# A change to a kernel

A Trainium2 kernel in raw Bass for eight cores. Each change is traced through the code before it is run; then its result is given, and at the end why.

## The inputs

From the reference program:

~~~python
kernel_name = 'mk_seq_postln_d1_jaxref_1024_6555d8'
def setup_inputs(seed: int = 0):
    np.random.seed(seed)
    _w = jnp.asarray
    def _L0_attn_setup():
        import jax, jax.numpy as jnp
        import numpy as np
        B, S, D, H = (2, 2048, 1024, 16)
        HD = D // H
        key = jax.random.key(seed)
        k1, k2, k3 = jax.random.split(key, 3)
        x = jax.random.normal(k1, (B, S, D), dtype=jnp.float32)
        c_attn_kernel = 0.02 * jax.random.normal(k2, (3 * D, D), dtype=jnp.float32)
        c_attn_bias = jnp.zeros((3 * D,), dtype=jnp.float32)
        c_proj_kernel = 0.02 * jax.random.normal(k3, (D, D), dtype=jnp.float32)
        c_proj_bias = jnp.zeros((D,), dtype=jnp.float32)
        return {'hidden_states': x, 'c_attn_kernel': c_attn_kernel, 'c_attn_bias': c_attn_bias, 'c_proj_kernel': c_proj_kernel, 'c_proj_bias': c_proj_bias}
    _L0_attn_in = _L0_attn_setup()
    def _L0_ffn_setup():
        import jax, jax.numpy as jnp
        import numpy as np
        N_EMBD = 1024
        N_STATE = 4096
        key = jax.random.key(seed)
        k_x, k_w1, k_b1, k_w2, k_b2 = jax.random.split(key, 5)
        x = jax.random.normal(k_x, (4, 2048, N_EMBD), dtype=jnp.float32)
        w1 = jax.random.normal(k_w1, (N_EMBD, N_STATE), dtype=jnp.float32) * (1.0 / np.sqrt(N_EMBD))
        b1 = jax.random.normal(k_b1, (N_STATE,), dtype=jnp.float32) * 0.02
        w2 = jax.random.normal(k_w2, (N_STATE, N_EMBD), dtype=jnp.float32) * (1.0 / np.sqrt(N_STATE))
        b2 = jax.random.normal(k_b2, (N_EMBD,), dtype=jnp.float32) * 0.02
        return {'x': x, 'w1': w1, 'b1': b1, 'w2': w2, 'b2': b2}
    _L0_ffn_in = _L0_ffn_setup()
    _d = {
        "L0_attn_hidden_states": _L0_attn_in["hidden_states"],
        "L0_attn_c_attn_kernel": _L0_attn_in["c_attn_kernel"],
        "L0_attn_c_attn_bias": _L0_attn_in["c_attn_bias"],
        "L0_attn_c_proj_kernel": _L0_attn_in["c_proj_kernel"],
        "L0_attn_c_proj_bias": _L0_attn_in["c_proj_bias"],
        "L0_ffn_w1": _L0_ffn_in["w1"],
        "L0_ffn_b1": _L0_ffn_in["b1"],
        "L0_ffn_w2": _L0_ffn_in["w2"],
        "L0_ffn_b2": _L0_ffn_in["b2"],
    }
    _x0 = _d["L0_attn_hidden_states"]
    _d["L0_attn_hidden_states"] = jax.random.normal(jax.random.fold_in(jax.random.key(seed), 1), (8, 4096, 1024), dtype=_x0.dtype)
    del _x0
    return _d
~~~

## The kernel

This version passes the check below.

~~~python
import numpy as np
import ml_dtypes
from collections import deque
import concourse.bass as bass
import concourse.mybir as mybir
from concourse.bass_utils import run_bass_kernel_spmd
F32 = mybir.dt.float32
BF16 = mybir.dt.bfloat16
AF = mybir.ActivationFunctionType
ALU = mybir.AluOpType
AX = mybir.AxisListType
S = 4096
D = 1024
FF = 4096
NPAIR = 8
NG = 8
QB = 512
NKT = 32
TB = 256
NP = 7
NB = S // TB
EPS = 1e-5
HB = 2 * S + 32 * 260
class Lane:
    def __init__(self, nc, eng, name):
        self.eng = eng
        self.sem = nc.alloc_semaphore("s_" + name)
        self.count = 0
        self.items = []
        self.fuse = name in ("act", "dve")
    def put(self, emit, *after, mark=True):
        if mark:
            self.count += 1
        self.items.append((emit, after, (self.sem, 1) if mark else None))
        return (self.sem, self.count) if mark else None
    def dma(self, slot, out, in_, *after):
        slot.value += 16
        self.items.append(
            (lambda e=self.eng: e.dma_start(out=out, in_=in_), after, (slot.sem, 16))
        )
        return (slot.sem, slot.value)
    def run(self):
        seen = {}
        for emit, after, inc in self.items:
            waits = {}
            for tok in after:
                if tok is None:
                    continue
                sem, val = tok
                if seen.get(sem, 0) >= val:
                    continue
                waits[sem] = max(waits.get(sem, 0), val)
            for sem, val in waits.items():
                seen[sem] = val
            todo = list(waits.items())
            held = todo.pop() if (todo and self.fuse) else None
            for sem, val in todo:
                self.eng.wait_ge(sem, val)
            done = emit()
            first, last = done if isinstance(done, tuple) else (done, done)
            if held is not None:
                first.wait_op(held[0], held[1], "sem-ge")
            if inc is not None:
                last.then_inc(inc[0], inc[1])
class Slot:
    def __init__(self, nc, name):
        self.sem = nc.alloc_semaphore("d_" + name)
        self.value = 0
def build_nc():
    nc = bass.Bass("TRN2", target_bir_lowering=False)
    def din(name, shape):
        return nc.dram_tensor(name, shape, F32, kind="ExternalInput").ap()
    x_d = din("x", [S, D])
    xb_d = din("xb", [NG, 128, 8 * QB])
    wqk_d = din("wqk", [NPAIR, 128, 2048])
    wv_d = din("wv", [4, 128, 2048])
    wp_d = din("wp", [D, D])
    w1_d = din("w1", [D, FF])
    w2_d = din("w2", [FF, D])
    bqk_d = din("bqk", [128, 16])
    bv_d = din("bv", [1, D])
    bp_d = din("bp", [1, D])
    b1_d = din("b1", [128, 32])
    b2_d = din("b2", [1, D])
    out_d = nc.dram_tensor("out", [S, D], F32, kind="ExternalOutput").ap()
    attn_d = nc.dram_tensor("attn_s", [128, NPAIR, S], BF16, kind="Internal").ap()
    idb_d = nc.inline_tensor(np.eye(128, dtype=np.float32).astype(ml_dtypes.bfloat16), "idb")
    tri = (np.arange(128)[None, :] >= np.arange(128)[:, None]).astype(np.float32)
    tri_d = nc.inline_tensor(tri.astype(ml_dtypes.bfloat16), "tri")
    def sb(name, cols, dt, parts=128):
        return nc.alloc_sbuf_tensor(name, [parts, cols], dt).ap()
    idb = sb("idb_s", 128, BF16)
    tri_s = sb("tri_s", 128, BF16)
    ones = sb("ones", 128, BF16)
    bqk = sb("bqk_s", 16, F32)
    b1 = sb("b1_s", 32, F32)
    stat = sb("stat", 512, F32)
    cb = sb("cb", 64, F32)
    lnst = sb("lnst", 256, F32)
    cexp = sb("cexp", 4, F32)
    rden = sb("rden", 16, F32)
    bvb = sb("bvb", D, F32)
    wpT = sb("wpT", 8 * 1024, BF16)
    bigA = sb("xT", 8 * S, BF16)
    bigB = sb("qkv", 2 * HB, BF16)
    bigC = sb("work", 27 * 1024, BF16)
    xT = bigA
    w1 = bigA
    q2 = [bigB[:, HB * i : HB * i + S] for i in range(2)]
    k2 = [bigB[:, HB * i + S : HB * i + 2 * S] for i in range(2)]
    va = [bigB[:, HB * i + 2 * S : HB * i + HB] for i in range(2)]
    w2 = [bigB[:, HB * (k // 16) + 1024 * (k % 16) : HB * (k // 16) + 1024 * (k % 16) + 1024]
          for k in range(32)]
    c_at = [0]
    def cut(cols, dt=BF16):
        n = cols * (2 if dt == F32 else 1)
        a = bigC[:, c_at[0] : c_at[0] + n]
        c_at[0] += n
        assert c_at[0] <= 27 * 1024, c_at[0]
        return a.bitcast(F32) if dt == F32 else a
    wqk = [cut(2048) for _ in range(2)]
    wv = [cut(2048) for _ in range(2)]
    pbuf = [cut(1024) for _ in range(NP)]
    attN = [cut(512) for _ in range(2)]
    attC = [cut(512) for _ in range(4)]
    sq = [cut(512) for _ in range(2)]
    work_end = c_at[0]
    c_at[0] = 0
    xbuf = [cut(2048, F32)]
    x2b = cut(2048)
    x2T = [cut(2048)]
    atb = [None, cut(2048)]
    x2T.append(cut(2048))
    xbuf.append(cut(2048, F32))
    c_at[0] = work_end
    atb[0] = cut(2048)
    b2b = cut(D, F32)
    xbuf.insert(1, cut(2048, F32))
    hbuf = [sq[i // 2][:, TB * (i % 2) : TB * (i % 2) + TB] for i in range(4)]
    bpb = bvb
    PS = nc.alloc_psum_tensor("ps", [128, 4096], F32).ap()
    def bank(i):
        return PS[:, 512 * i : 512 * i + 512]
    pe = Lane(nc, nc.tensor, "pe")
    act = Lane(nc, nc.scalar, "act")
    dve = Lane(nc, nc.vector, "dve")
    pool = Lane(nc, nc.gpsimd, "pool")
    sp = Lane(nc, nc.sync, "sp")
    t, v, sc, gp = nc.tensor, nc.vector, nc.scalar, nc.gpsimd
    slots = {}
    def slot(name):
        if name not in slots:
            slots[name] = Slot(nc, name)
        return slots[name]
    ld_x = [None] * NG
    ld_qk = {}
    ld_v = {}
    xTv = xT.rearrange("p (f g c) -> p f g c", f=8, g=NG)
    pool.dma(slot("wqk0"), wqk[0][:, 0:1024], wqk_d[0][:, 0:1024])
    first_x = []
    for f in range(0, 8, 2):
        first_x += [pool.dma(slot(f"x0_{f}"), xTv[:, f : f + 2, 0, :],
                             xb_d[0][:, QB * f : QB * f + 2 * QB].rearrange("p (f c) -> p f c", f=2)), None]
        if f == 2:
            ld_qk[0] = pool.dma(slot("wqk0b"), wqk[0][:, 1024:2048], wqk_d[0][:, 1024:2048])
    ld_q0 = (slots["wqk0"].sem, 16)
    ld_x[0] = first_x[6]
    ld_v[0] = pool.dma(slot("wv0"), wv[0], wv_d[0])
    for g in range(1, NG):
        ld_x[g] = pool.dma(slot(f"x{g}"), xTv[:, :, g, :],
                           xb_d[g].rearrange("p (f c) -> p f c", f=8))
        if g == 1:
            ld_qk[1] = pool.dma(slot("wqk1"), wqk[1], wqk_d[1])
    ld_v[1] = pool.dma(slot("wv1"), wv[1], wv_d[1])
    ld_wp = pool.dma(slot("wp"), wpT.rearrange("p (k c) -> p k c", k=8),
                     wp_d.rearrange("(k p) c -> p k c", p=128))
    ld_bqk = sp.dma(slot("bqk"), bqk, bqk_d, first_x[0])
    ld_tri = sp.dma(slot("tri"), tri_s, tri_d.ap())
    ld_bv = sp.dma(slot("bv"), bvb, bv_d.broadcast_to([128, D]), first_x[4])
    ld_idb = sp.dma(slot("idb"), idb, idb_d.ap())
    ld_b1 = sp.dma(slot("b1"), b1, b1_d)
    t_ones = dve.put(lambda: v.memset(ones, 1.0))
    t_va = [dve.put(lambda i=i: v.memset(
        va[i].rearrange("p (a c) -> p a c", c=65)[:, :, 64:65], 1.0)) for i in range(2)]
    t_cexp = dve.put(lambda: v.memset(cexp, -0.5))
    t_warm = dve.put(lambda: v.memset(sq[0], 0.0))
    def warm():
        for _ in range(30):
            r = t.matmul(bank(6), ones, sq[0], start=True, stop=True)
        return r
    pe.put(warm, t_warm, t_ones)
    gb_free = [None, None]
    gb_next = [0]
    gb_open = [False, False]
    def gbank(opens=False):
        i = gb_next[0]
        if gb_open[i]:
            i = 1 - i
        gb_next[0] = 1 - i
        gb_open[i] = opens
        return i
    t_qk = {}
    t_cb = {}
    t_v = {}
    wqk_done = {}
    wv_done = {}
    q2_done = {}
    va_done = {}
    sq_free = [None, None]
    sq_next = [0]
    t_rd = {}
    t_kmn = {}
    def qk_steps(p, qi, g):
        st = {}
        w = wqk[p % 2]
        def step(fc):
            def go():
                if fc == 0:
                    st["b"] = gbank(True)
                b = st["b"]
                last = fc == 7
                gb_open[b] = not last
                tok = pe.put(
                    lambda: t.matmul(
                        bank(4 + b),
                        w[:, 1024 * qi + 128 * fc : 1024 * qi + 128 * fc + 128],
                        xT[:, S * fc + QB * g : S * fc + QB * g + QB],
                        start=fc == 0, stop=last),
                    *((gb_free[b], ld_q0 if (p, qi) == (0, 0) else ld_qk[p], ld_x[g] if g else None)
                      if fc == 0 else ()),
                    *((first_x[fc],) if g == 0 else ()), mark=last)
                if last:
                    dst = (q2 if qi == 0 else k2)[p % 2][:, QB * g : QB * g + QB]
                    ev = dve.put(
                        lambda: v.tensor_scalar(
                            dst, bank(4 + b), bqk[:, 8 * qi + p : 8 * qi + p + 1], None, ALU.add),
                        tok, ld_bqk, q2_done.get(p - 2))
                    gb_free[b] = ev
                    t_qk[p, qi, g] = ev
                    wqk_done[p] = tok
            return go
        return [(1.0, step(fc)) for fc in range(8)]
    def norm_steps(p, qi, g):
        def square():
            i = sq_next[0]
            sq_next[0] = 1 - i
            src = (q2 if qi == 0 else k2)[p % 2][:, QB * g : QB * g + QB]
            tsq = dve.put(lambda: v.tensor_mul(sq[i], src, src), t_qk[p, qi, g], sq_free[i])
            st["i"], st["t"] = i, tsq
        def summed():
            i, b = st["i"], gbank()
            tok = pe.put(lambda: t.matmul(bank(4 + b), ones, sq[i], start=True, stop=True),
                         st["t"], t_ones, gb_free[b])
            sq_free[i] = tok
            c = 16 * p + 8 * qi + g
            ev = dve.put(lambda: v.reduce_max(stat[:, c : c + 1], bank(4 + b), axis=AX.X), tok)
            gb_free[b] = ev
            t_rd[p, qi, g] = ev
        st = {}
        return square, summed
    def bound(p, g):
        kc = 16 * p + 8 + g
        qc = 16 * p + g
        m = 128 + 8 * p + g
        if g == 0:
            t_kmn[p, g] = dve.put(
                lambda: v.tensor_scalar_mul(stat[:, m : m + 1], stat[:, kc : kc + 1], -0.0625),
                t_rd[p, 1, g])
        else:
            t_kmn[p, g] = dve.put(
                lambda: v.scalar_tensor_tensor(
                    stat[:, m : m + 1], stat[:, kc : kc + 1], -0.0625, stat[:, m - 1 : m],
                    ALU.mult, ALU.min),
                t_rd[p, 1, g], t_kmn[p, g - 1])
        t_cb[p, g] = dve.put(
            lambda: v.scalar_tensor_tensor(
                cb[:, 8 * p + g : 8 * p + g + 1], stat[:, qc : qc + 1], -0.0625,
                stat[:, m : m + 1], ALU.mult, ALU.add),
            t_kmn[p, g], t_rd[p, 0, g])
    def qk_block(p, g):
        sq0, sm0 = norm_steps(p, 0, g)
        sq1, sm1 = norm_steps(p, 1, g)
        def fin():
            sm1()
            bound(p, g)
        out = qk_steps(p, 0, g)
        out.append((0.0, sq0))
        kst = qk_steps(p, 1, g)
        out += kst[:6]
        out.append((1.0, sm0))
        out += kst[6:]
        out.append((0.0, sq1))
        return out, [(1.0, fin)]
    def v_steps(vp, a):
        st = {}
        w = wv[vp % 2]
        def step(h):
            def go():
                if h == 0:
                    st["b"] = gbank(True)
                b = st["b"]
                gb_open[b] = h < 3
                tok = None
                for fc in (2 * h, 2 * h + 1):
                    last = fc == 7
                    tok = pe.put(
                        lambda fc=fc, last=last: t.matmul(
                            bank(4 + b)[:, 0:256],
                            xT[:, S * fc + 128 * a : S * fc + 128 * a + 128],
                            w[:, 256 * fc : 256 * fc + 256],
                            start=fc == 0, stop=last),
                        *((gb_free[b], ld_v[vp], ld_x[a // 4]) if fc == 0 else ()), mark=last)
                if h == 3:
                    ev = dve.put(
                        lambda: v.tensor_tensor(
                            va[vp % 2].rearrange("p (a h c) -> p a h c", a=NKT, h=4)[:, a, :, 0:64],
                            bank(4 + b)[:, 0:256].rearrange("p (h c) -> p h c", h=4),
                            bvb[:, 256 * vp : 256 * vp + 256].rearrange("p (h c) -> p h c", h=4),
                            ALU.add),
                        tok, ld_bv, va_done.get(vp - 2))
                    gb_free[b] = ev
                    t_v[vp, a] = ev
                    wv_done[vp] = tok
            return go
        return [(1.0, step(h)) for h in range(4)]
    def joined(blocks):
        out, tail = [], []
        for work, nxt in blocks:
            out += work[:4] + tail + work[4:]
            tail = nxt
        return out + tail
    def qkv0(g):
        work, tail = qk_block(0, g)
        for a in range(4 * g, 4 * g + 4):
            vs = v_steps(0, a)
            if a == 4 * g:
                vs = vs[:2] + tail + vs[2:]
            work += vs
        return work
    def next_steps(p):
        out = []
        if p + 1 < NPAIR:
            out += joined([qk_block(p + 1, g) for g in range(NG)])
        tiles = {1: (1, 0, 32), 2: (2, 0, 16), 3: (2, 16, 32), 4: (3, 0, 16), 5: (3, 16, 32)}
        if p in tiles:
            vp, lo, hi = tiles[p]
            vs = [s for a in range(lo, hi) for s in v_steps(vp, a)]
            out = vs + out
        return out
    units = [(p, g, j) for p in range(NPAIR) for g in range(NG) for j in range(4 * g + 4)]
    NU = len(units)
    t_st = {}
    t_ex = {}
    t_pv = {}
    uev_tok = [None, None]
    pool_last = [None]
    attC_free = [None] * 4
    t_attn = {}
    def first_col(g, j):
        return max(0, 128 * (j - 4 * g))
    def put_scores(i):
        p, g, j = units[i]
        c0 = first_col(g, j)
        u = i % 2
        def go():
            a = b = None
            for h in range(2):
                b = t.matmul(
                    PS[:, 1024 * u + 512 * h + c0 : 1024 * u + 512 * h + 512],
                    k2[p % 2][64 * h : 64 * h + 64, 128 * j : 128 * j + 128],
                    q2[p % 2][64 * h : 64 * h + 64, QB * g + c0 : QB * g + QB],
                    start=True, stop=True)
                a = a or b
            return a, b
        t_st[i] = pe.put(go, t_ex.get(i - 2), t_qk[p, 0, g], t_qk[p, 1, g])
    def put_exp(i):
        p, g, j = units[i]
        c0 = first_col(g, j)
        u = i % 2
        pb = pbuf[i % NP].rearrange("p (h c) -> p h c", h=2)[:, :, c0:]
        ps = PS[:, 1024 * u : 1024 * u + 1024].rearrange("p (h c) -> p h c", h=2)[:, :, c0:]
        tok = act.put(
            lambda: sc.activation(pb, ps, AF.Exp, bias=cb[:, 8 * p + g : 8 * p + g + 1], scale=0.125),
            t_cb[p, g], t_pv.get(i - NP), t_st[i])
        t_ex[i] = tok
        if j < 4 * g:
            return tok
        def mask():
            a = b = None
            for h in range(2):
                q = pbuf[i % NP][:, 512 * h + c0 : 512 * h + c0 + 128]
                b = v.tensor_tensor(q, q, tri_s, ALU.mult)
                a = a or b
            return a, b
        return dve.put(mask, tok, ld_tri)
    t_p = {}
    turns = deque()
    attN_free = [None] * 2
    def put_values(i):
        p, g, j = units[i]
        last = j == 4 * g + 3
        w = va[(p // 2) % 2]
        def go():
            r = a = None
            for h in range(2):
                o = 260 * j + 65 * (2 * (p % 2) + h)
                for c in range(max(0, j - 4 * g), 4):
                    r = t.matmul(bank(6 + h)[:, 65 * c : 65 * c + 65],
                                 pbuf[i % NP][:, 512 * h + 128 * c : 512 * h + 128 * c + 128],
                                 w[:, o : o + 65], start=j == 0 and c == 0, stop=j == 4 * g + c,
                                 skip_group_check=True)
                    a = a or r
            return a, r
        t_pv[i] = pe.put(go, t_p[i], t_v[p // 2, j], *((uev_tok[0], *t_va) if j == 0 else ()))
        if last:
            q2_done[p] = va_done[p // 2] = t_pv[i]
            divide(p, g, t_pv[i])
            turns.append((i, p, g))
    def divide(p, g, tok):
        n = (NG * p + g) % 2
        acc = PS[:, 3072:4096].rearrange("p (h c) -> p h c", h=2)[:, :, 0:260].rearrange(
            "p h (q e) -> p h q e", q=4)
        r = rden[:, 8 * n : 8 * n + 8].rearrange("p (h q o) -> p h q o", h=2, q=4)
        rc = dve.put(lambda: v.reciprocal(r, acc[:, :, :, 64:65]), tok)
        uev_tok[0] = dve.put(
            lambda: v.tensor_tensor(attN[n].rearrange("p (q h e) -> p h q e", q=4, h=2),
                                    acc[:, :, :, 0:64], r.broadcast_to([128, 2, 4, 64]), ALU.mult),
            rc, attN_free[n])
    def turn_block(p, g):
        k = NG * p + g
        u = gbank()
        pb = bank(4 + u).bitcast(BF16)
        done = uev_tok[0]
        def go():
            r = a = None
            for c in range(4):
                r = t.transpose(pb[:, 128 * c : 128 * c + 128], attN[k % 2][:, 128 * c : 128 * c + 128], idb)
                a = a or r
            return a, r
        attN_free[k % 2] = tok = pe.put(go, done, gb_free[u], ld_idb)
        gb_free[u] = ev = dve.put(lambda: v.tensor_copy(attC[k % 4], pb[:, 0:512]), tok, attC_free[k % 4])
        t_attn[p, g] = attC_free[k % 4] = sp.dma(
            slot(f"at{k % 4}"), attn_d[:, p, QB * g : QB * g + QB], attC[k % 4], ev)
    ld_w1 = []
    ld_w2 = []
    def load_w1():
        for f in range(8):
            ld_w1.append(pool.dma(
                slot(f"w1_{f}"), w1[:, FF * f : FF * f + FF], w1_d[128 * f : 128 * f + 128, :],
                wqk_done[NPAIR - 1], wv_done[3], ld_w1[f - 2] if f > 1 else None))
    def load_w2(lo, hi, *after):
        for c in range(lo, hi):
            ld_w2.append(pool.dma(
                slot(f"w2_{c}"), bigB[:, HB * (c // 8) + 2048 * (c % 8) : HB * (c // 8) + 2048 * (c % 8) + 2048]
                .rearrange("p (k c) -> p k c", k=2),
                w2_d[256 * c : 256 * c + 256, :].rearrange("(k p) c -> p k c", p=128),
                (ld_w1 + ld_w2)[-3], *after))
    ld_vec = {}
    block_mem = [None, (), ()]
    t_x = {}
    t_at = {}
    st_out = {}
    t_atfree = {}
    t_xT = {}
    x2T_free = {}
    def load_x(b):
        n = b % 3
        if b == 0:
            ld_vec["bp"] = sp.dma(slot("bp"), bpb, bp_d.broadcast_to([128, D]), t_v[3, NKT - 1])
            ld_vec["b2"] = sp.dma(slot("b2"), b2b, b2_d.broadcast_to([128, D]), va_done[2])
            block_mem[0] = (wqk_done[NPAIR - 1], wqk_done[NPAIR - 2], wv_done[2], wv_done[3])
        t_x[b] = sp.dma(slot(f"xr{n}"), xbuf[n].rearrange("p (c f) -> p c f", c=2),
                        x_d[TB * b : TB * b + TB, :].rearrange("(c p) f -> p c f", p=128),
                        st_out.get(b - 3), *(block_mem[n] if b < 3 else ()))
    def load_at(b):
        t_at[b] = sp.dma(slot(f"ar{b % 2}"), atb[b % 2].rearrange("p (k c) -> p k c", k=8),
                         attn_d[:, :, TB * b : TB * b + TB],
                         t_attn[NPAIR - 1, b // 2], t_attn[NPAIR - 2, b // 2], t_atfree.get(b - 2),
                         *((end_pe,) if b == 1 else ()))
    def load_block(b):
        if b < NB:
            load_x(b)
            load_at(b)
    pj_free = [None, None]
    pj_next = [0]
    t_y = {}
    t_pre = {}
    t_x2 = {}
    t_x2b = {}
    x2b_free = [None, None]
    def add_bias(b):
        n = b % 3
        for c in range(2):
            pool_last[0] = t_pre[b, c] = pool.put(
                lambda c=c: gp.tensor_tensor(
                    xbuf[n][:, 1024 * c : 1024 * c + 1024], xbuf[n][:, 1024 * c : 1024 * c + 1024],
                    bpb, ALU.add),
                t_x[b], ld_vec["bp"], pool_last[0])
    def norm_of(b, c, which, after):
        n = b % 3
        o = 64 * which + 32 * c
        y = xbuf[n][:, 1024 * c : 1024 * c + 1024]
        bs = [dve.put(lambda h=h: v.bn_stats(lnst[:, o + 6 * h : o + 6 * h + 6],
                                             y[:, 512 * h : 512 * h + 512]), after[h]) for h in range(2)]
        ag = dve.put(lambda: v.bn_aggr(lnst[:, o + 12 : o + 14], lnst[:, o : o + 12]), *bs)
        ve = dve.put(lambda: v.tensor_scalar_add(lnst[:, o + 14 : o + 15], lnst[:, o + 13 : o + 14], EPS), ag)
        pool_last[0] = rs = pool.put(lambda: gp.tensor_tensor(lnst[:, o + 16 : o + 17], lnst[:, o + 14 : o + 15],
                                               cexp[:, 0:1], ALU.pow), ve, t_cexp, pool_last[0])
        nm = dve.put(lambda: v.scalar_tensor_tensor(
            lnst[:, o + 17 : o + 18], lnst[:, o + 12 : o + 13], -1.0, lnst[:, o + 16 : o + 17],
            ALU.mult, ALU.mult), rs)
        return lnst[:, o + 16 : o + 17], lnst[:, o + 17 : o + 18], nm
    def proj_steps(b, early=False):
        n = b % 3
        out = []
        for c in range(2):
            for oh in range(2):
                st = {}
                def step(k, c=c, oh=oh, st=st):
                    def go():
                        if k == 0:
                            if early:
                                st["b"] = gbank(True)
                            else:
                                st["b"] = pj_next[0]
                                pj_next[0] = 1 - pj_next[0]
                        u = st["b"]
                        if early:
                            gb_open[u] = k < 7
                        out_bank, held = (bank(4 + u), gb_free) if early else (bank(6 + u), pj_free)
                        tok = pe.put(
                            lambda: t.matmul(
                                out_bank, atb[b % 2][:, 256 * k + 128 * c : 256 * k + 128 * c + 128],
                                wpT[:, 1024 * k + 512 * oh : 1024 * k + 512 * oh + 512],
                                start=k == 0, stop=k == 7),
                            *((held[u], t_at[b], ld_wp) if k == 0 else ()), mark=k == 7)
                        if k == 7:
                            y = xbuf[n][:, 1024 * c + 512 * oh : 1024 * c + 512 * oh + 512]
                            held[u] = t_y[b, c, oh] = dve.put(
                                lambda: v.tensor_tensor(y, out_bank, y, ALU.add), tok, t_pre[b, c])
                            t_atfree[b] = tok
                            if oh == 1:
                                norm1(b, c)
                    return go
                out += [(1.0, step(k)) for k in range(8)]
        return out
    def norm1(b, c):
        n = b % 3
        scl, sft, nm = norm_of(b, c, 0, [t_y[b, c, 0], t_y[b, c, 1]])
        y = xbuf[n][:, 1024 * c : 1024 * c + 1024]
        t_x2b[b, c] = dve.put(
            lambda: v.tensor_scalar(x2b[:, 1024 * c : 1024 * c + 1024], y, scl, sft, ALU.mult, ALU.add),
            nm, x2b_free[c])
        aff = dve.put(lambda: v.tensor_scalar(y, y, scl, sft, ALU.mult, ALU.add), nm, t_x2b[b, c])
        pool_last[0] = t_x2[b, c] = pool.put(
            lambda: gp.tensor_tensor(y, y, b2b, ALU.add), aff, ld_vec["b2"], pool_last[0])
    def turn_steps(b, early=False):
        out = []
        for c in range(2):
            def go(c=c):
                if early:
                    u = gbank()
                    pb, held = bank(4 + u).bitcast(BF16), gb_free
                else:
                    u = pj_next[0]
                    pj_next[0] = 1 - u
                    pb, held = bank(6 + u).bitcast(BF16), pj_free
                def turns():
                    r = a = None
                    for f in range(8):
                        r = t.transpose(pb[:, 128 * f : 128 * f + 128],
                                        x2b[:, 1024 * c + 128 * f : 1024 * c + 128 * f + 128], idb)
                        a = a or r
                    return a, r
                tok = pe.put(turns, t_x2b[b, c], held[u], ld_idb)
                x2b_free[c] = tok
                held[u] = t_xT[b, c] = dve.put(
                    lambda: v.tensor_copy(
                        x2T[b % 2].rearrange("p (f c) -> p f c", f=8)[:, :, 128 * c : 128 * c + 128],
                        pb.rearrange("p (f c) -> p f c", f=8)),
                    tok, x2T_free.get(b - 2))
            out.append((2.0, go))
        return out
    for c, go in qkv0(0):
        go()
    fill = deque()
    credit = [0.0]
    rate = [0.0]
    def run_fill(all_=False):
        while fill and (all_ or credit[0] >= fill[0][0]):
            c, go = fill.popleft()
            credit[0] -= c
            go()
        if all_ or not fill:
            credit[0] = 0.0
    waiting = deque()
    put_scores(0)
    for i, (p, g, j) in enumerate(units):
        if j == 0:
            if p == 0:
                run_fill(all_=True)
                if g + 1 < NG:
                    fill.extend(qkv0(g + 1))
                    rate[0] = 34.0 / (4 * g + 3)
                else:
                    fill.extend(next_steps(0))
                    rate[0] = sum(c for c, _ in fill) / 28.0
            elif g == 0:
                run_fill(all_=True)
                if p + 1 < NPAIR and p + 1 not in ld_qk:
                    ld_qk[p + 1] = pool.dma(slot(f"wqk{(p + 1) % 2}"), wqk[(p + 1) % 2], wqk_d[p + 1],
                                            wqk_done[p - 1])
                if p in (2, 4):
                    vp = p // 2 + 1
                    ld_v[vp] = pool.dma(slot(f"wv{vp % 2}"), wv[vp % 2], wv_d[vp], wv_done[vp - 2])
                fill.extend(next_steps(p))
                rate[0] = sum(c for c, _ in fill) / 138.0
            if p == NPAIR - 1 and g == 0:
                load_x(0)
                load_x(1)
                add_bias(0)
                load_w1()
            if p == NPAIR - 1 and g == 1:
                load_w2(0, 8, q2_done[NPAIR - 2])
            if p == NPAIR - 1 and g == 3:
                load_at(0)
            if p == NPAIR - 1 and g == 6:
                fill.extend(proj_steps(0, True) + [(10.0, lambda: None)] + turn_steps(0, True))
                rate[0] = 0.9
        if p == 0 and g == NG - 1 and j == 28:
            run_fill(all_=True)
        if i + 1 < NU:
            if units[i + 1][0] != p:
                run_fill(all_=True)
            elif p == 0 and units[i + 1][1] != g:
                run_fill(all_=True)
            put_scores(i + 1)
        t_p[i] = put_exp(i)
        credit[0] += rate[0]
        run_fill()
        waiting.append(i)
        hold = 3 if units[waiting[0]][2] == 0 and i + 1 < NU else 2
        while waiting and i - waiting[0] >= hold:
            put_values(waiting.popleft())
            hold = 2
        while turns and i - turns[0][0] >= 5:
            turn_block(*turns.popleft()[1:])
    while waiting:
        put_values(waiting.popleft())
    while turns:
        turn_block(*turns.popleft()[1:])
    end_pe = t_pv[NU - 1]
    end_turn = attN_free[(NPAIR * NG - 1) % 2]
    block_mem[2] = (end_pe, end_turn)
    load_at(1)
    load_w2(8, 16, end_pe, t_at[1])
    load_block(2)
    add_bias(1)
    pj_free[0] = pj_free[1] = uev_tok[0]
    f1_free = [gb_free[0], gb_free[1]]
    t_f1 = {}
    t_h = {}
    h_free = [None] * 4
    f2_free = [None] * 4
    f2_free[0] = f2_free[1] = t_ex[NU - 2]
    f2_free[2] = f2_free[3] = t_ex[NU - 1]
    def put_f1(ui):
        b, hc = divmod(ui, 32)
        def go():
            r = a = None
            for f in range(8):
                r = t.matmul(bank(4 + ui % 2)[:, 0:TB],
                             w1[:, FF * f + 128 * hc : FF * f + 128 * hc + 128],
                             x2T[b % 2][:, TB * f : TB * f + TB], start=f == 0, stop=f == 7)
                a = a or r
            return a, r
        t_f1[ui] = pe.put(go, f1_free[ui % 2], t_xT[b, 0], t_xT[b, 1], *(ld_w1 if ui == 0 else ()))
        x2T_free[b] = t_f1[ui]
        f1_free[ui % 2] = t_h[ui] = act.put(
            lambda: sc.activation(hbuf[ui % 4], bank(4 + ui % 2)[:, 0:TB], AF.Gelu, bias=b1[:, hc : hc + 1]),
            t_f1[ui], h_free[ui % 4], ld_b1)
    def put_f2(ui):
        b, hc = divmod(ui, 32)
        def go():
            r = a = None
            for c in range(2):
                for oh in range(2):
                    r = t.matmul(bank(2 * c + oh), hbuf[ui % 4][:, 128 * c : 128 * c + 128],
                                 w2[hc][:, 512 * oh : 512 * oh + 512],
                                 start=hc == 0, stop=hc == 31)
                    a = a or r
            return a, r
        tok = pe.put(go, t_h[ui], ld_w2[hc // 2], *(f2_free if hc == 0 else ()))
        h_free[ui % 4] = tok
        return tok
    def finish(b, tok):
        n = b % 3
        sts = []
        for c in range(2):
            ys = []
            for oh in range(2):
                y = xbuf[n][:, 1024 * c + 512 * oh : 1024 * c + 512 * oh + 512]
                f2_free[2 * c + oh] = dve.put(
                    lambda c=c, oh=oh, y=y: v.tensor_tensor(y, bank(2 * c + oh), y, ALU.add),
                    tok, t_x2[b, c])
                ys.append(f2_free[2 * c + oh])
            sts.append(ys)
        fin = []
        for c in range(2):
            scl, sft, nm = norm_of(b, c, 1, sts[c])
            y = xbuf[n][:, 1024 * c : 1024 * c + 1024]
            fin.append(dve.put(
                lambda y=y, scl=scl, sft=sft: v.tensor_scalar(y, y, scl, sft, ALU.mult, ALU.add), nm))
        st_out[b] = sp.dma(slot(f"st{n}"), out_d[TB * b : TB * b + TB, :].rearrange("(c p) f -> p c f", p=128),
                           xbuf[n].rearrange("p (c f) -> p c f", c=2), *fin)
    extra = deque()
    credit = 0.0
    put_f1(0)
    put_f1(1)
    for ui in range(32 * NB):
        b, hc = divmod(ui, 32)
        if hc == (4 if b == 0 else 0) and b + 1 < NB:
            extra.extend(proj_steps(b + 1))
        if hc == 20 and b + 1 < NB:
            extra.extend(turn_steps(b + 1))
        if hc == 2 and b + 2 < NB:
            add_bias(b + 2)
        credit += 2.0
        while extra and credit >= extra[0][0]:
            c, go = extra.popleft()
            credit -= c
            go()
        if not extra:
            credit = 0.0
        tok = put_f2(ui)
        if ui + 2 < 32 * NB:
            put_f1(ui + 2)
        if hc == 31:
            finish(b, tok)
            load_block(b + 3)
    for name, s_ in slots.items():
        if name.startswith("st"):
            sp.items.append((lambda: None, ((s_.sem, s_.value),), None))
    with nc.Block() as blk:
        @blk.tensor
        def _(eng):
            pe.run()
        @blk.scalar
        def _(eng):
            act.run()
        @blk.vector
        def _(eng):
            dve.run()
        @blk.gpsimd
        def _(eng):
            pool.run()
        @blk.sync
        def _(eng):
            sp.run()
    return nc
def make_in_maps(inputs, n_cores=8):
    x = np.ascontiguousarray(inputs["L0_attn_hidden_states"])
    wqkv = np.asarray(inputs["L0_attn_c_attn_kernel"])
    bqkv = np.asarray(inputs["L0_attn_c_attn_bias"])
    c = np.ascontiguousarray
    shared = {
        "wqk": c(wqkv[: 2 * D].reshape(2, 8, 128, 8, 128).transpose(1, 4, 0, 3, 2)).reshape(8, 128, 2048),
        "wv": c(wqkv[2 * D :].reshape(4, 256, 8, 128).transpose(0, 3, 2, 1)).reshape(4, 128, 2048),
        "wp": c(np.asarray(inputs["L0_attn_c_proj_kernel"]).T),
        "w1": c(inputs["L0_ffn_w1"]),
        "w2": c(inputs["L0_ffn_w2"]),
        "bqk": c(bqkv[: 2 * D].reshape(16, 128).T),
        "bv": c(bqkv[2 * D :]).reshape(1, D),
        "bp": c(inputs["L0_attn_c_proj_bias"]).reshape(1, D),
        "b1": c(np.asarray(inputs["L0_ffn_b1"]).reshape(32, 128).T),
        "b2": c(inputs["L0_ffn_b2"]).reshape(1, D),
    }
    maps = []
    for i in range(n_cores):
        xb = c(x[i].reshape(NG, QB, 8, 128).transpose(0, 3, 2, 1)).reshape(NG, 128, 8 * QB)
        maps.append(dict(shared, x=c(x[i]), xb=xb))
    return maps
def kernel(**inputs):
    n_cores = 8
    nc = build_nc()
    in_maps = make_in_maps(inputs, n_cores)
    res = run_bass_kernel_spmd(nc, in_maps, core_ids=list(range(n_cores)))
    return np.stack([r["out"] for r in res.results], axis=0)
~~~

## The check

Each version is built for the chip and then run in the instruction-level simulator with its race detector on. The run must end, and the outputs must be finite and agree with the reference within bounds. A version can fail by a data race, a semaphore race, a deadlock, NaN or inf, wrong values, a read of memory that it has not written, or a refusal by the build. The simulator fills memory that was never written with NaN and refuses most reads of bytes that still belong to an earlier tile.

## Change 1, to the kernel above

~~~diff
--- before.py
+++ after.py
@@ -18,6 +18,7 @@
 NKT = 32
 TB = 256
 NP = 7
+GAP = 3.0
 NB = S // TB
 EPS = 1e-5
 HB = 2 * S + 32 * 260
@@ -207,6 +208,7 @@
     q2_done = {}
     va_done = {}
     sq_free = [None, None]
+    t_sq = [None, None]
     sq_next = [0]
     t_rd = {}
     t_kmn = {}
@@ -337,15 +339,96 @@
                 vs = vs[:2] + tail + vs[2:]
             work += vs
         return work
+    def two_tiles(lhs0, rhs0, out0, lhs1, rhs1, out1, start, stop, after, mark):
+        def go():
+            x = t.matmul(out0, lhs0, rhs0, start=start, stop=stop, skip_group_check=True)
+            y = t.matmul(out1, lhs1, rhs1, start=start, stop=stop, skip_group_check=True)
+            return x, y
+        return pe.put(go, *after, mark=mark)
+    def qk_pairs(p, g):
+        w = wqk[p % 2]
+        def step(n):
+            def go():
+                turned, fc = divmod(n, 8)
+                if n == 0:
+                    gb_open[0] = gb_open[1] = True
+                qi0, qi1 = (1, 0) if turned else (0, 1)
+                o0 = 1024 * qi0 + 128 * fc
+                o1 = 1024 * qi1 + 128 * fc
+                xs = slice(S * fc + QB * g, S * fc + QB * g + QB)
+                tok = two_tiles(
+                    w[0:64, o0 : o0 + 128], xT[0:64, xs], bank(4 + qi0),
+                    w[64:128, o1 : o1 + 128], xT[64:128, xs], bank(4 + qi1),
+                    n == 0, n == 15,
+                    (gb_free[0], gb_free[1], ld_qk[p], ld_x[g]) if n == 0 else (), n == 15)
+                if n == 15:
+                    for qi in range(2):
+                        dst = (q2, k2)[qi][p % 2][:, QB * g : QB * g + QB]
+                        gb_free[qi] = t_qk[p, qi, g] = dve.put(
+                            lambda qi=qi, dst=dst: v.tensor_scalar(
+                                dst, bank(4 + qi), bqk[:, 8 * qi + p : 8 * qi + p + 1], None, ALU.add),
+                            tok, ld_bqk, q2_done.get(p - 2))
+                    for qi in range(2):
+                        src = (q2, k2)[qi][p % 2][:, QB * g : QB * g + QB]
+                        t_sq[qi] = dve.put(lambda qi=qi, src=src: v.tensor_mul(sq[qi], src, src),
+                                           t_qk[p, qi, g], sq_free[qi])
+                    wqk_done[p] = tok
+                    gb_open[0] = gb_open[1] = False
+            return go
+        return [(1.0 + (GAP if n == 0 else 0.0), step(n)) for n in range(16)]
+    def norm_pair(p, g):
+        def go():
+            for qi in range(2):
+                tok = pe.put(lambda qi=qi: t.matmul(bank(4 + qi), ones, sq[qi], start=True, stop=True),
+                             t_sq[qi], t_ones, gb_free[qi])
+                sq_free[qi] = tok
+                c = 16 * p + 8 * qi + g
+                gb_free[qi] = t_rd[p, qi, g] = dve.put(
+                    lambda qi=qi, c=c: v.reduce_max(stat[:, c : c + 1], bank(4 + qi), axis=AX.X), tok)
+            bound(p, g)
+        return [(3.0 + GAP, go)]
+    def v_pairs(vp, a):
+        w = wv[vp % 2]
+        def step(n):
+            def go():
+                turned, fc = divmod(n, 8)
+                if n == 0:
+                    gb_open[0] = gb_open[1] = True
+                b0, b1 = (1, 0) if turned else (0, 1)
+                c0, c1 = (S * fc + 128 * (a + b0), S * fc + 128 * (a + b1))
+                ws = slice(256 * fc, 256 * fc + 256)
+                tok = two_tiles(
+                    xT[0:64, c0 : c0 + 128], w[0:64, ws], bank(4 + b0)[:, 0:256],
+                    xT[64:128, c1 : c1 + 128], w[64:128, ws], bank(4 + b1)[:, 0:256],
+                    n == 0, n == 15,
+                    (gb_free[0], gb_free[1], ld_v[vp], ld_x[a // 4]) if n == 0 else (), n == 15)
+                if n == 15:
+                    for b in range(2):
+                        gb_free[b] = t_v[vp, a + b] = dve.put(
+                            lambda b=b: v.tensor_tensor(
+                                va[vp % 2].rearrange("p (a h c) -> p a h c", a=NKT, h=4)[:, a + b, :, 0:64],
+                                bank(4 + b)[:, 0:256].rearrange("p (h c) -> p h c", h=4),
+                                bvb[:, 256 * vp : 256 * vp + 256].rearrange("p (h c) -> p h c", h=4),
+                                ALU.add),
+                            tok, ld_bv, va_done.get(vp - 2))
+                    wv_done[vp] = tok
+                    gb_open[0] = gb_open[1] = False
+            return go
+        return [(0.5 + (GAP if n == 0 else 0.0), step(n)) for n in range(16)]
+    def next_qk(p, lo, hi):
+        out = []
+        for g in range(lo, hi):
+            out += qk_pairs(p, g) + norm_pair(p, g)
+        return out
     def next_steps(p):
+        tiles = {1: (1, 0, 32), 2: (2, 0, 16), 3: (2, 16, 32), 4: (3, 0, 16), 5: (3, 16, 32)}
         out = []
-        if p + 1 < NPAIR:
-            out += joined([qk_block(p + 1, g) for g in range(NG)])
-        tiles = {1: (1, 0, 32), 2: (2, 0, 16), 3: (2, 16, 32), 4: (3, 0, 16), 5: (3, 16, 32)}
         if p in tiles:
             vp, lo, hi = tiles[p]
-            vs = [s for a in range(lo, hi) for s in v_steps(vp, a)]
-            out = vs + out
+            for a in range(lo, hi, 2):
+                out += v_pairs(vp, a)
+        if p + 1 < NPAIR:
+            out += next_qk(p + 1, 0, NG)
         return out
     units = [(p, g, j) for p in range(NPAIR) for g in range(NG) for j in range(4 * g + 4)]
     NU = len(units)
@@ -373,6 +456,7 @@
                 a = a or b
             return a, b
         t_st[i] = pe.put(go, t_ex.get(i - 2), t_qk[p, 0, g], t_qk[p, 1, g])
+        order[1] = True
     def put_exp(i):
         p, g, j = units[i]
         c0 = first_col(g, j)
@@ -396,22 +480,39 @@
     t_p = {}
     turns = deque()
     attN_free = [None] * 2
-    def put_values(i):
+    halves = deque()
+    order = [0, False]
+    def queue_values(i):
+        halves.extend([(i, True), (i, False)])
+    def run_halves():
+        while halves and (halves[0][1] or order[1]):
+            i, first = halves.popleft()
+            if not first:
+                order[0] = 1 - order[0]
+            put_half(i, order[0], first)
+            order[1] = False
+    def put_half(i, swap, first):
         p, g, j = units[i]
         last = j == 4 * g + 3
         w = va[(p // 2) % 2]
         def go():
             r = a = None
-            for h in range(2):
-                o = 260 * j + 65 * (2 * (p % 2) + h)
-                for c in range(max(0, j - 4 * g), 4):
+            for c in range(max(0, j - 4 * g), 4):
+                for half in range(2):
+                    h = half ^ swap
+                    o = 260 * j + 65 * (2 * (p % 2) + h)
+                    rows = slice(64 * half, 64 * half + 64)
                     r = t.matmul(bank(6 + h)[:, 65 * c : 65 * c + 65],
-                                 pbuf[i % NP][:, 512 * h + 128 * c : 512 * h + 128 * c + 128],
-                                 w[:, o : o + 65], start=j == 0 and c == 0, stop=j == 4 * g + c,
-                                 skip_group_check=True)
+                                 pbuf[i % NP][rows, 512 * h + 128 * c : 512 * h + 128 * c + 128],
+                                 w[rows, o : o + 65], start=first and j == 0 and c == 0,
+                                 stop=not first and j == 4 * g + c, skip_group_check=True)
                     a = a or r
             return a, r
-        t_pv[i] = pe.put(go, t_p[i], t_v[p // 2, j], *((uev_tok[0], *t_va) if j == 0 else ()))
+        after = (t_p[i], t_v[p // 2, j], *((uev_tok[0], *t_va) if j == 0 else ())) if first else ()
+        tok = pe.put(go, *after, mark=not first)
+        if first:
+            return
+        t_pv[i] = tok
         if last:
             q2_done[p] = va_done[p // 2] = t_pv[i]
             divide(p, g, t_pv[i])
@@ -591,6 +692,7 @@
             c, go = fill.popleft()
             credit[0] -= c
             go()
+            order[1] = True
         if all_ or not fill:
             credit[0] = 0.0
     waiting = deque()
@@ -601,10 +703,9 @@
                 run_fill(all_=True)
                 if g + 1 < NG:
                     fill.extend(qkv0(g + 1))
-                    rate[0] = 34.0 / (4 * g + 3)
-                else:
-                    fill.extend(next_steps(0))
-                    rate[0] = sum(c for c, _ in fill) / 28.0
+                lo, hi = {4: (0, 1), 5: (1, 2), 6: (2, 4), 7: (4, 8)}.get(g, (0, 0))
+                fill.extend(next_qk(1, lo, hi))
+                rate[0] = sum(c for c, _ in fill) / (4 * g + 3)
             elif g == 0:
                 run_fill(all_=True)
                 if p + 1 < NPAIR and p + 1 not in ld_qk:
@@ -627,8 +728,7 @@
             if p == NPAIR - 1 and g == 6:
                 fill.extend(proj_steps(0, True) + [(10.0, lambda: None)] + turn_steps(0, True))
                 rate[0] = 0.9
-        if p == 0 and g == NG - 1 and j == 28:
-            run_fill(all_=True)
+        run_halves()
         if i + 1 < NU:
             if units[i + 1][0] != p:
                 run_fill(all_=True)
@@ -636,17 +736,24 @@
                 run_fill(all_=True)
             put_scores(i + 1)
         t_p[i] = put_exp(i)
+        run_halves()
         credit[0] += rate[0]
         run_fill()
         waiting.append(i)
         hold = 3 if units[waiting[0]][2] == 0 and i + 1 < NU else 2
         while waiting and i - waiting[0] >= hold:
-            put_values(waiting.popleft())
+            queue_values(waiting.popleft())
             hold = 2
-        while turns and i - turns[0][0] >= 5:
+        while turns and i - turns[0][0] >= 5 and not gb_open[0] and not gb_open[1]:
             turn_block(*turns.popleft()[1:])
+            order[1] = True
     while waiting:
-        put_values(waiting.popleft())
+        queue_values(waiting.popleft())
+    while halves:
+        run_halves()
+        if halves:
+            pe.put(lambda: t.matmul(bank(4)[:, 0:128], ones, idb, start=True, stop=True), gb_free[0], mark=False)
+            order[1] = True
     while turns:
         turn_block(*turns.popleft()[1:])
     end_pe = t_pv[NU - 1]
~~~

### Trace

1. The diff, hunk by hunk.
- `GAP` and `t_sq`: a fill cost and a token list.
- `two_tiles`: two K=64 matmuls, rows 0:64 and 64:128, in one PE item, no wait between items.
- `qk_pairs`: 16 steps into banks 4 and 5, then writes of `q2`, `k2`, `sq[0..1]`.
- `norm_pair`: `ones` matmuls into banks 4 and 5, `stat`, `bound`.
- `v_pairs`: 16 steps into banks 4 and 5, columns 0:256, then `va`.
- `next_qk`, `next_steps`: the new steps replace `qk_block` and `v_steps` for later pairs.
- `put_scores`, `run_fill`, `turn_block`: set `order[1]`.
- `put_half`: the value matmuls into banks 6 and 7 split by rows into two PE items.
- Main loop: `next_qk(1, ...)` from g=4, the `j == 28` flush removed, `turn_block` gated on `gb_open`.
- Tail: a filler matmul into `bank(4)[:, 0:128]`.

2. Operands. `w[0:64]` with `xT[0:64]`, and `w[64:128]` with `xT[64:128]`, start on the same partition within each matmul. Outputs are 128 partitions by 512, 256, 128 or 65 fp32 columns, each inside one bank. The filler takes `ones` and `idb`, both bf16 128×128. All legal. No memory is added.

3. Sums in `qk_pairs`. For n=0..7, rows 0:64 of the q weights go to bank 4 and rows 64:128 of the k weights to bank 5. For n=8..15, rows 0:64 of k go to bank 5 and rows 64:128 of q to bank 4. Each bank receives all 1024 contraction rows. `start` at n=0 covers both banks once. The arithmetic is complete, and `v_pairs` has the same shape with tiles `a`, `a+1` under one `ld_x[a // 4]`, since `a` is even.

4. Row tiles sharing a bank. The Trainium skill, "PSUM — Partial Sum Buffer", states that different row tiles may not access one bank at the same time, that software must synchronise them, and that such a pair of writes raises a collision or gives wrong sums. The PE order at the turn is:
- n=7: rows 0:64 → bank 4, rows 64:128 → bank 5.
- n=8: rows 0:64 → bank 5, rows 64:128 → bank 4.

Does anything separate the second matmul of n=7 from the first of n=8? The `after` argument is `(...) if n == 0 else ()` and `mark` is `n == 15`, so n=7 increments nothing and n=8 waits on nothing. The Trainium skill, "TensorE: Matmul & The Clock Gate", states that matmuls start and end in program order but that different row groups run concurrently, a few ns apart. Program order therefore does not keep these two writes to bank 5 apart in time.

5. Are n=7 and n=8 adjacent on PE? `run_fill` loops `while fill and (all_ or credit[0] >= fill[0][0])` and puts nothing between steps.
- p=0, g=4: fill is `qkv0(5)`, cost 16+1+1+16=34, plus `next_qk(1, 0, 1)`, cost 19+6=25. The rate is 59/19≈3.1 per unit.
- After 5 units credit totals 15.5, after 16 units 49.7, after 17 units 52.8. The pair steps begin at cumulative cost 38 (n=0), so n=7 ends at 45 and n=8 at 46.
- After 14 units credit is 43.5 (n≤5 done), after 15 it is 46.6. Steps n=6, 7 and 8 run in one `run_fill` call.

So at unit j=14 of (p=0, g=4), rows 64:128 → bank 5 is followed directly by rows 0:64 → bank 5, all four quadrants, columns 0:512, with no semaphore. This placement is fixed when the program is built, so it holds on every schedule.

6. An earlier place, `put_half`. Unit 0 is queued at i=3 (`hold = 3`). At i=4, the first `run_halves` emits the first half with `swap=0`: rows 0:64 → bank 6, rows 64:128 → bank 7, `mark=False`. `order[1] = False` then holds back the second half. Since g changes between units 3 and 4 only, `put_scores(5)` comes next: rows 0:64 → bank 2, rows 64:128 → bank 3. The second `run_halves` flips `order[0]` to 1 and emits rows 0:64 → bank 7, rows 64:128 → bank 6, with `after = ()`. Banks 6 and 7 are thus written by both row tiles with only two score matmuls between them. `put_scores(5)` waits on `t_ex[3]` and `t_qk[0, ·, 1]`, none of which depends on the first half. The separation is two instructions, not a semaphore. Whether the simulator accepts intervening matmuls as ordering, the Trainium skill does not say. This place is possible from unit 0; step 5 does not depend on it.

7. Second half to next first half. Unit 1's first half uses `order[0]` unchanged (1), so each row tile keeps its bank. That boundary is closed by `put_half(i, order[0], first)` flipping only when `not first`.

8. Accumulation flags. At j=0, c=0, `start` clears banks 6 and 7 once each. Columns c=1..3 find clear bits and overwrite, and the second half accumulates. `divide` waits on `t_pv[i]`, the last matmul of the second half. Values are right if the writes land.

9. Tokens at build time. `put_exp(i)` reads `t_pv.get(i - NP)`. A unit is queued at most 3 iterations late and its halves run in the next iteration, 4 < 7, so the token exists. `uev_tok[0]` for j=0 is read after the previous unit's second half, by deque order. `next_qk(1, ...)` covers g ranges 0:1, 1:2, 2:4, 4:8, and the flush before `put_scores` of p=1 sets every `t_qk[1, ·, g]` and `t_cb`. Dropping the `j == 28` flush removes no wait.

10. Banks 4 and 5 against `turn_block`. It is gated on both `gb_open` flags being clear and waits `gb_free[u]`. Between n=15 and `norm_pair`, a turn updates `gb_free[u]`, which `norm_pair` reads when it runs. `sq[qi]` writes wait `sq_free[qi]`, set by `summed` or `norm_pair`. `attN[n]` is reused two groups later; an open pair of about 16 steps at rate near 2 delays a turn some 8 units, against groups of 4, 8, 12 units. The turn for (p, 0) could slip toward `divide(p, 2)`, about 20 units later, and stays within that margin.

11. Tail. The filler waits `gb_free[0]` and is unmarked; later transposes and `put_f1` into bank 4 are full-array PE writes behind it in program order. Closed.

12. Weighing. The build should accept the operands, and no wait cycle appears. The half split of step 6 puts two row tiles into banks 6 and 7 with no semaphore from the first unit on. The turn of step 5 puts two row tiles back to back into bank 5, certain on every schedule. `skip_group_check=True` carries no wait. The forecast is an unordered pair of TensorE writes to one PSUM bank, reported as a race before any output is compared.

Verdict before the run: it fails with a data race (chance of passing: 17 in 100).

### Result

The version failed with a data race.

~~~text
PsumBankConflict: PSUM bank conflict (core 0): PE WRITE(ps) and the earlier PE WRITE(ps) both use PSUM bank 7, partitions 0-31, and nothing orders them: the earlier instruction is PE instruction #148 and engine PE is only synchronized with PE instructions through #122. PSUM collision: two Tensor Engine matmuls from different row tiles (stationary operands at SBUF partitions 64 and 0, tiling mode 64x128) write the same PSUM bank quadrant (partitions 0-127 and 0-127) without ordering. The PE array runs different row tiles of one tiling mode concurrently; on trn2 this is NRT error 1004 (PSUM_COLLISION) at 4 or more fp32 columns per matmul and silently wrong sums at 1-2 columns.
Prior Instruction I-217 :  PE Matmult out=[dt.float32@ps_set+3779:[[4096, 128], [1, 65]]] in=[dt.bfloat16@qkv_set+2121793:[[33024, 64], [1, 65]], dt.bfloat16@work_set+1778560:[[27648, 64], [1, 128]]] start_tensor_calc=False stop_tensor_calc=False tile_size=(64, 128) tile_position=(64, 0) 
Current Instruction I-221 :  PE Matmult out=[dt.float32@ps_set+3584:[[4096, 128], [1, 65]]] in=[dt.bfloat16@qkv_set+8257:[[33024, 64], [1, 65]], dt.bfloat16@work_set+8704:[[27648, 64], [1, 128]]] start_tensor_calc=False stop_tensor_calc=True tile_size=(64, 128) tile_position=(0, 0) 
~~~

## Trying a fix

Step 6 found it: I-217 (#148, rows 64, bank 7) ends a first half; I-221 (rows 0, bank 7) opens its second, while PE is synchronised only through #122. Each row swap needs a completion wait, including n=7 to n=8 of `qk_pairs` (step 5) and `v_pairs`.

~~~diff
--- before.py
+++ after.py
@@ -347,4 +347,5 @@
         return pe.put(go, *after, mark=mark)
     def qk_pairs(p, g):
+        prev = [None]
         w = wqk[p % 2]
         def step(n):
@@ -361,5 +362,7 @@
                     w[64:128, o1 : o1 + 128], xT[64:128, xs], bank(4 + qi1),
                     n == 0, n == 15,
-                    (gb_free[0], gb_free[1], ld_qk[p], ld_x[g]) if n == 0 else (), n == 15)
+                    (gb_free[0], gb_free[1], ld_qk[p], ld_x[g]) if n == 0
+                    else (prev[0],) if n == 8 else (), n in (7, 15))
+                prev[0] = tok
                 if n == 15:
                     for qi in range(2):
@@ -389,4 +392,5 @@
         return [(3.0 + GAP, go)]
     def v_pairs(vp, a):
+        prev = [None]
         w = wv[vp % 2]
         def step(n):
@@ -402,5 +406,7 @@
                     xT[64:128, c1 : c1 + 128], w[64:128, ws], bank(4 + b1)[:, 0:256],
                     n == 0, n == 15,
-                    (gb_free[0], gb_free[1], ld_v[vp], ld_x[a // 4]) if n == 0 else (), n == 15)
+                    (gb_free[0], gb_free[1], ld_v[vp], ld_x[a // 4]) if n == 0
+                    else (prev[0],) if n == 8 else (), n in (7, 15))
+                prev[0] = tok
                 if n == 15:
                     for b in range(2):
@@ -483,4 +489,5 @@
     halves = deque()
     order = [0, False]
+    t_half = [None]
     def queue_values(i):
         halves.extend([(i, True), (i, False)])
@@ -509,7 +516,8 @@
                     a = a or r
             return a, r
-        after = (t_p[i], t_v[p // 2, j], *((uev_tok[0], *t_va) if j == 0 else ())) if first else ()
-        tok = pe.put(go, *after, mark=not first)
+        after = (t_p[i], t_v[p // 2, j], *((uev_tok[0], *t_va) if j == 0 else ())) if first else (t_half[0],)
+        tok = pe.put(go, *after)
         if first:
+            t_half[0] = tok
             return
         t_pv[i] = tok
~~~

Each swap now waits for the last matmul before it, whose completion covers the earlier ones. Every awaited token is already queued on PE, so no wait cycle can form. The PE semaphore gains 1152 counts from the halves, plus one per pair block. The remaining risk is a hidden fault: the tightest place found is `turn_block` for (5, 7), emitted just before `divide(6, 1)` reuses its `attN` buffer. That order holds by count, so passing is likely. Chance of passing: 85 in 100.

The patched version passed the check.

The run confirms that the patched version has no unordered bank write in the simulator; it was not run on a chip. The patch cures the fault: each second half waits for the completion of its own first half. It gives up the overlap of row tiles at each swap and keeps the split. The hunks in `qk_pairs` and `v_pairs` were not tested alone, so their need is read from the code.

## Why change 1 failed

The Trainium skill, "PSUM — Partial Sum Buffer", gives the rule: different row tiles must not write one bank at once, and software must synchronise them. The original `put_values` used all 128 rows, so it had no such pair.

On a chip a real overlap at 65 columns raises error 1004. Whether this pair overlaps across two score matmuls is not run; the adjacent n=7, n=8 pair likely would.

The trace in hindsight. Step 6 decided it, but rated this place only "possible", and step 12 called the pair of step 5 the certain one. The result settles that doubt: intervening matmuls do not count as ordering, and this pair is met first. Step 5 recounts correctly (38, 45, 46; 43.5, 46.6), but the failing run stopped before it, and the patched version already has a wait there, so no run reported that pair.

Step 9 is false in "its halves run in the next iteration": unit 1 is queued at i=3 and its second half is put at i=5. The lag of 4 still holds. Step 10's "rate near 2" is false for p=6, where the fill costs 8·25 = 200 over 138, about 1.45 per unit, so a pair holds both banks for about 10 units, not 8. Its margin of 20 units is also not the smallest: `attN` passes from (p, 7) to (p+1, 1) in 12 units, which the step did not check.

To carry over. When matmuls of different row tiles of one tiling mode write one PSUM bank in the same quadrant, whether or not they accumulate into the same columns, find every point where the bank passes from one row tile to the other. Check that the later matmul is ordered after the completion of the earlier one, by a wait on an increment attached to it or to an instruction that completes after it, directly or through another engine, or by an explicit drain on PE between them; unrelated matmuls placed between them are not an ordering.
